# A change to a kernel

A Trainium2 kernel in raw Bass. Each change is traced through the code before it is run; then its result is given, and at the end why.

## The inputs

From the reference program:

~~~python
kernel_name = 'mk_flamingo_gated_d1_seqx_r4_cf50c5'
~~~

The reference program's inputs, by name, type and shape:

~~~text
x: float32 [8, 256, 512]
ctx_2048: float32 [8, 256, 512]
g_xattn: float32 [1]
g_ffn: float32 [1]
L0_xattn_Wq: float32 [512, 512]
L0_xattn_Wk: float32 [128, 512]
L0_xattn_Wv: float32 [128, 512]
L0_xattn_Wfc: float32 [512, 512]
L0_xattn_bfc: float32 [512]
L0_ffn_router_weight: float32 [8, 512]
L0_ffn_sh_gate: float32 [2048, 512]
L0_ffn_sh_up: float32 [2048, 512]
L0_ffn_sh_down: float32 [512, 2048]
L0_ffn_r_gate: float32 [256, 512]
L0_ffn_r_up: float32 [256, 512]
L0_ffn_r_down: float32 [512, 256]
~~~

## The kernel

This version passes the check below. Parts that the changes do not touch are left out, as marked.

~~~python
import numpy as np
import concourse.bass as bass
from concourse import mybir
from contextlib import ExitStack
B, S, D = 8, 256, 512
HEADS, GROUPS, DH = 32, 8, 16
SHARED, ROUTED, EXPERTS = 2048, 256, 8
P = 128
T = B * S
DC = D // P
BLOCK = 2 * S
BLOCKS = T // BLOCK
TILES = BLOCK // P
HC = P // DH
CHUNKS = HEADS // HC
STEPS = 2 * CHUNKS
RH = HEADS // GROUPS
KV = GROUPS * DH
UNITS = 8
# ... lines 20 to 23 left out
VW = 32
SC = 256
SECTIONS = (SHARED + ROUTED) // SC
IC = SC // P
GUW = DC * SC
SECW = 2 * GUW + IC * D
EPS = 1e-5
def build(nc, x, ctxT, wq, wk, wv, wfc, bfc, g_x, g_f, w_ffn, w_r, out):
# ... lines 32 to 35 left out
    with ExitStack() as ctx:
        def sem(name):
            return ctx.enter_context(nc.semaphore(name))
        def sb(name, shape, dt=f32, where=ctx):
            return where.enter_context(nc.sbuf_tensor(name, shape, dt))
# ... lines 41 to 45 left out
        mv = sb("mv", [P, 2, T // P, 2])
        rstd = sb("rstd", [P, 2, T // P])
        nmr = sb("nmr", [P, 2, T // P])
        power = sb("power", [P, T // P])
        stats = sb("stats", [P, T // P, 6])
        xn = sb("xn", [P, 4, D])
        wr_raw = sb("wr_raw", [P, DC * EXPERTS])
        wr = sb("wr", [P, DC, 32])
        att = ExitStack()
        wq_h = sb("wq_h", [P, DC, D], f32r, att)
        wq_l = sb("wq_l", [P, DC, D], f32r, att)
        wkv_h = sb("wkv_h", [P, 2, DC, KV], f32r, att)
        wkv_l = sb("wkv_l", [P, 2, DC, KV], f32r, att)
        xnT_h = sb("xnT_h", [P, DC, BLOCK], f32r, att)
# ... lines 60 to 77 stand in the diff
        tbias = sb("tbias", [P, D], f32, att)
# ... lines 79 to 101 stand in the diff
        hid = sb("hid", [P, IC, BLOCK])
        logT = sb("logT", [P, BLOCK])
        top = sb("top", [P, T // P, EXPERTS])
        comb = sb("comb", [P, 4, T // P])
        bank = [ctx.enter_context(nc.psum_tensor(f"bank{i}", [P, 512], f32)) for i in range(8)]
        SMB, STB, OTB, TPB, PJ = bank[0:2], bank[2:4], bank[4], bank[5], bank[6:8]
# ... lines 108 to 111 left out
        q_wr = [sem(f"q_wr{c}") for c in range(CHUNKS)]
        k_wr = sem("k_wr")
        q_rd = [sem(f"q_rd{c}") for c in range(CHUNKS)]
# ... lines 115 to 122 left out
        xn_ok, x_tr, x_hi, x_lo, xb_ok = sem("xn_ok"), sem("x_tr"), sem("x_hi"), sem("x_lo"), sem("xb_ok")
        q_pr, q_hi, q_lo = sem("q_pr"), sem("q_hi"), sem("q_lo")
        k_pr, k_hi, k_lo = sem("k_pr"), sem("k_hi"), sem("k_lo")
        v_cp, vt_tr, vt_cp = sem("v_cp"), sem("vt_tr"), sem("vt_cp")
        f_mm, f_add, ln2_one, ln2_ok = sem("f_mm"), sem("f_add"), sem("ln2_one"), sem("ln2_ok")
        sm_full, max_ok = sem("sm_full"), sem("max_ok")
        mt_tr, mt_cp = sem("mt_tr"), sem("mt_cp")
        st_full, exp_ok, pv_ok = sem("st_full"), sem("exp_ok"), sem("pv_ok")
        ob_ok, rden_ok, norm_ok, at_ok, a_hi, a_lo = (sem("ob_ok"), sem("rden_ok"), sem("norm_ok"), sem("at_ok"),
                                                      sem("a_hi"), sem("a_lo"))
        w_hi2, w_split, rs2_ok, nm2_ok = sem("w_hi2"), sem("w_split"), sem("rs2_ok"), sem("nm2_ok")
        xn2_ok, x2_tr, x2_hi, x2_lo = sem("xn2_ok"), sem("x2_tr"), sem("x2_hi"), sem("x2_lo")
        gu_full, silu_ok, hid_ok, h_hi, h_lo = sem("gu_full"), sem("silu_ok"), sem("hid_ok"), sem("h_hi"), sem("h_lo")
# ... lines 136 to 141 stand in the diff
            with eng.Fori(1, BLOCKS - 1) as t:
                body(t, False, False)
            body(BLOCKS - 1, False, True)
        def sections(eng, body):
            body(0, 0)
            with eng.Fori(0, (SECTIONS - 3) // 2) as i:
                body(2 * i + 1, 1)
                body(2 * i + 2, 0)
            body(SECTIONS - 2, 1)
            body(SECTIONS - 1, 0)
        @block.sync
        def _(sp):
# ... lines 154 to 159 left out
            def write_q_high(tb, oc):
                sp.wait_ge(q_hi, CHUNKS * tb + oc + 1)
                sp.dma_start(q_scr[0, tb, oc, :, :], r(qx_h[:, oc % 2, :])).then_inc(q_wr[oc], 16)
            def write_q_low(tb, oc):
                sp.wait_ge(q_lo, CHUNKS * tb + oc + 1)
                sp.dma_start(q_scr[1, tb, oc, :, :], r(qx_l[:, oc % 2, :])).then_inc(q_wr[oc], 16)
            def read_q(tb, bb, c, n, fresh):
                if not fresh:
                    sp.wait_ge(st_full, UNITS * n)
                sp.wait_ge(q_wr[c], 32 * (tb + 1))
                for row, part in ((0, 0), (DH, 0), (2 * DH, 1)):
                    src = q_scr[part, tb, c, :, bb * S:(bb + 1) * S].rearrange("(h d) q -> d h q", d=DH)
                    sp.dma_start(r(q_st[row:row + DH, c, :, :]), src).then_inc(q_rd[c], 16)
            def write_k(tb):
                sp.wait_ge(k_hi, tb + 1)
                sp.wait_ge(k_lo, tb + 1)
                sp.dma_start(k_scr[0, tb, :, :], r(kx_h[:, :])).then_inc(k_wr, 16)
                sp.dma_start(k_scr[1, tb, :, :], r(kx_l[:, :])).then_inc(k_wr, 16)
            def read_k(tb, bb):
                sp.wait_ge(k_wr, 32 * (tb + 1))
                for row, part in ((0, 0), (DH, 1), (2 * DH, 0)):
                    src = k_scr[part, tb, :, bb * S:(bb + 1) * S].rearrange("(g d) s -> d g s", d=DH)
                    sp.dma_start(r(k_st[row:row + DH, bb, :, :]), src).then_inc(k_rd[bb], 16)
            def put_max(n, slot):
                sp.wait_ge(mt_cp, n + 1)
                for qt in range(2):
                    sp.dma_start(r(q_st[MROW:MROW + 1, slot, :, qt * P:(qt + 1) * P]),
                                 r(mT[qt * HC:(qt + 1) * HC, :])).then_inc(m_rd, 16)
# ... lines 188 to 202 left out
            sp.dma_start(wfc_raw[:, :], wfc).then_inc(in_wfc, 16)
# ... lines 204 to 212 left out
            def body(t, first, last):
                for s in range(STEPS):
                    n = STEPS * t + s
                    if s == 0:
                        if not first:
                            sp.wait_ge(st_full, UNITS * n)
# ... lines 219 to 248 left out
                    elif s == 0:
                        sp.wait_ge(q_lo, CHUNKS * BLOCKS)
                        sp.wait_ge(k_lo, BLOCKS)
                        sp.wait_ge(v_cp, BLOCKS)
                        for sc in range(2):
                            sp.dma_start(w_raw[:, sc, :], w_ffn[sc, :, :]).then_inc(in_w[sc], 16)
            blocks(sp, body)
            def section(sc, par):
                if isinstance(sc, int) and sc + 2 >= SECTIONS:
                    return
                sp.wait_ge(w_split, sc + 1)
                sp.dma_start(w_raw[:, par, :], w_ffn[sc + 2, :, :]).then_inc(in_w[par], 16)
# ... lines 261 to 271 left out
        def _(pool):
# ... lines 273 to 287 left out
            for lot, (a, b) in enumerate(((0, TILES), (TILES, T // P))):
                pool.wait_ge(bn_two, b)
                root(0, a, b)
                pool.wait_ge(var_ok, lot + 1)
                g.tensor_tensor(rstd[:, 0, a:b], rstd[:, 0, a:b], power[:, 0:b - a], ALU.pow).then_inc(rs_ok, 1)
# ... lines 293 to 309 left out
            def split_w(sc, par):
                pool.wait_ge(in_w[par], 8 * (sc - par) + 16)
                if isinstance(sc, int) and sc == 0:
                    pool.wait_ge(q_lo, CHUNKS * BLOCKS)
                    pool.wait_ge(v_cp, BLOCKS)
                if isinstance(sc, int) and sc == 1:
                    pool.wait_ge(f_add, TILES * BLOCKS)
                    pool.wait_ge(a_lo, STEPS * BLOCKS)
                if not isinstance(sc, int) or sc >= 2:
                    pool.wait_ge(y_full, TILES * BLOCKS * (sc - 1))
                pool.sem_inc(passed)
                g.tensor_copy(w_h[par][:, :], w_raw[:, par, :]).then_inc(w_hi2, 1)
                pool.wait_ge(w_hi2, sc + 1)
# ... lines 323 to 326 left out
            for lot, (a, b) in enumerate(((0, 12), (12, 16))):
                pool.wait_ge(ln2_ok, b)
                root(1, a, b)
                pool.wait_ge(var_ok, lot + 3)
                g.tensor_tensor(rstd[:, 1, a:b], rstd[:, 1, a:b], power[:, 0:b - a], ALU.pow).then_inc(rs2_ok, 1)
# ... lines 332 to 337 left out
        def _(act):
            def copy(out, in_):
                return nc.scalar.activation(out, in_, ACT.Copy)
            def normalise(lot, i, slot):
                tile = xa[:, bass.ds(i, 1), :].rearrange("p a d -> p (a d)")
                return nc.scalar.activation(xn[:, slot, :], tile, ACT.Identity,
                                            bias=nmr[:, lot, bass.ds(i, 1)], scale=rstd[:, lot, bass.ds(i, 1)])
            def xn_tile(tb, j):
                if not (isinstance(tb, int) and tb == 0):
                    act.wait_ge(x_tr, TILES * (tb - 1) + j + 1)
                normalise(0, TILES * tb + j, j).then_inc(xn_ok, 1)
            def cx_high(tb, c):
# ... lines 350 to 352 left out
                copy(cx_h[:, c % 2, :], cx_raw[:, c % 2, :]).then_inc(cx_hi, 1)
            def x_high(tb, j):
                act.wait_ge(x_tr, TILES * tb + j + 1)
                if not (isinstance(tb, int) and tb == 0):
                    act.wait_ge(q_pr, CHUNKS * tb)
                copy(xnT_h[:, :, j * P:(j + 1) * P], PJ[j % 2][:, :].rearrange("p (c q) -> p c q", c=DC)).then_inc(x_hi, 1)
            def q_high(tb, oc):
                act.wait_ge(q_pr, CHUNKS * tb + oc + 1)
                if isinstance(tb, int) and tb == 0:
                    if oc >= 2:
                        act.wait_ge(q_wr[oc - 2], 32)
                else:
                    act.wait_ge(q_wr[(oc + 2) % 4], 32 * (tb + 1) if oc >= 2 else 32 * tb)
                copy(qx_h[:, oc % 2, :], PJ[(oc + 1) % 2][:, :]).then_inc(q_hi, 1)
            def k_high(tb):
# ... lines 368 to 370 left out
                copy(kx_h[:, :], PJ[0][:, :]).then_inc(k_hi, 1)
            def v_copy(tb):
# ... lines 373 to 375 left out
                copy(vT[:, :], PJ[1][:, :]).then_inc(v_cp, 1)
            def vt_copy(tb, bb):
                act.wait_ge(vt_tr, 2 * tb + bb + 1)
                if not (isinstance(tb, int) and tb == 0):
                    act.wait_ge(pv_ok, 4 * (STEPS * (tb - 1) + CHUNKS * (bb + 1)))
                copy(vals[:, bb, :, :, 0:DH],
                     PJ[(bb + 1) % 2][:, 0:S].rearrange("p (k g d) -> p k g d", k=S // P, g=GROUPS)).then_inc(vt_cp, 1)
            act.wait_ge(in_wkv, 32)
            copy(wkv_h[:, :, :, :].rearrange("p a c n -> p (a c n)"), wkv_raw).then_inc(w_hi, 1)
# ... lines 385 to 394 left out
            copy(wq_h[:, :, :].rearrange("p c n -> p (c n)"), wq_raw).then_inc(w_hi, 1)
# ... lines 396 to 405 left out
            copy(wfc_h[:, :, :].rearrange("p c n -> p (c n)"), wfc_raw[:, :]).then_inc(w_hi, 1)
            q_high(0, 2)
            q_high(0, 3)
            vt_copy(0, 0)
            act.wait_ge(nm_ok, 2)
            act.wait_ge(wfc_ok, 1)
            act.wait_ge(wq_ok, 1)
# ... lines 413 to 421 stand in the diff
                    n = STEPS * t + s
                    for u in range(UNITS):
                        p = u // 2
                        act.wait_ge(st_full, UNITS * n + u + 1)
                        if u % 2 == 0 and not (first and s == 0):
                            act.wait_ge(pv_ok, 4 * (n - 1) + p + 1)
                        nc.scalar.activation(probs[:, p, 2 * (u % 2):2 * (u % 2) + 2, :],
                                             STB[u % 2][:, :].rearrange("p (r q) -> p r q", r=2),
                                             ACT.Exp, scale=float(DH) ** -0.5).then_inc(exp_ok, 1)
                        if u == 4 and not (first and s == 0):
# ... lines 432 to 437 stand in the diff
                            xn_tile(nx, u)
                        if s == 0 and u in (2, 4):
                            x_high(nx, u // 2 - 1)
                        if s == 1 and u in (1, 3):
# ... lines 442 to 457 left out
                            q_high(nx, 2)
                        if s == 7 and u == 4:
                            q_high(nx, 3)
                        if s == 7 and u == 6:
# ... lines 462 to 477 stand in the diff
                    act.wait_ge(top_ok, T // P)
                    act.wait_ge(comb_ok, 1)
# ... lines 480 to 497 stand in the diff
                            act.wait_ge(y_full, TILES * (k - 1))
                        copy(hT_h[:, b % 2, ic, :], hid[:, ic, :]).then_inc(h_hi, 1)
            sections(act, section)
        @block.vector
        def _(dve):
            v = nc.vector
            def low(out, psum, high):
                return v.tensor_tensor(out, psum, high.bitcast(f32), ALU.subtract)
            def aggregate(lot, i, done):
                v.bn_aggr(mv[:, lot, i, :], stats[:, i, :]).then_inc(done, 1)
            def x_low(tb, j):
                dve.wait_ge(x_hi, TILES * tb + j + 1)
                sl = slice(j * P, (j + 1) * P)
                low(xnT_l[:, :, sl], PJ[j % 2][:, :].rearrange("p (c q) -> p c q", c=DC), xnT_h[:, :, sl]).then_inc(x_lo, 1)
            def q_low(tb, oc):
                dve.wait_ge(q_hi, CHUNKS * tb + oc + 1)
                low(qx_l[:, oc % 2, :], PJ[(oc + 1) % 2][:, :], qx_h[:, oc % 2, :]).then_inc(q_lo, 1)
            def k_low(tb):
                dve.wait_ge(k_hi, tb + 1)
                low(kx_l[:, :], PJ[0][:, :], kx_h[:, :]).then_inc(k_lo, 1)
            def maximum(n, u, par):
                qt, g2, half = u // 2 % 2, u // 4, u % 2
                dve.wait_ge(sm_full, UNITS * n + u + 1)
# ... lines 521 to 523 left out
                v.tensor_reduce(mcol[:, par, at:at + 2], SMB[u % 2][:, :].rearrange("p (r k) -> p r k", r=2),
                                AX.X, ALU.max).then_inc(max_ok, 1)
            def m_copy(n):
# ... lines 527 to 529 left out
                v.tensor_scalar(mT[:, :], TPB[0:16, 0:P], -1.0, None, ALU.mult).then_inc(mt_cp, 1)
            def tile_of(f):
                return xa[:, bass.ds(f, 1), :].rearrange("p a d -> p (a d)")
            def f_sum(t, bb, qt):
                f = TILES * t + 2 * bb + qt
                dve.wait_ge(f_mm, f + 1)
                dve.wait_ge(xb_ok, f + 1)
                v.scalar_tensor_tensor(tile_of(f), PJ[qt][:, :], tgx[:, :], tile_of(f), ALU.mult, ALU.add).then_inc(f_add, 1)
            def f_stats(t, bb, qt):
                f = TILES * t + 2 * bb + qt
                dve.wait_ge(f_add, f + 1)
                dve.wait_ge(bn_two, T // P)
                v.bn_stats(stats[:, bass.ds(f, 1), :].rearrange("p a k -> p (a k)"), tile_of(f)).then_inc(ln2_one, 1)
            def norm_rows(lot, a, b):
                dve.wait_ge(rs_ok, lot + 1)
                v.scalar_tensor_tensor(nmr[:, 0, a:b], mv[:, 0, a:b, 0], -1.0, rstd[:, 0, a:b],
                                       ALU.mult, ALU.mult).then_inc(nm_ok, 1)
# ... lines 547 to 553 left out
            def cx_low(c):
                dve.wait_ge(cx_hi, c + 1)
                low(cx_l[:, c % 2, :], cx_raw[:, c % 2, :], cx_h[:, c % 2, :]).then_inc(cx_split, 1)
            v.memset(k_st[0:ST, :, :, :].bitcast(f32), 1.0).then_inc(consts, 1)
# ... lines 558 to 576 left out
            v.tensor_scalar(tbias[:, :], tbias[:, :], tgx[:, :], None, ALU.mult).then_inc(tb_ok, 1)
# ... lines 578 to 581 left out
            v.tensor_tensor(wfc_l[:, :, :].rearrange("p c n -> p (c n)"), wfc_raw[:, :],
                            wfc_h[:, :, :].rearrange("p c n -> p (c n)").bitcast(f32),
                            ALU.subtract).then_inc(wfc_ok, 1)
            for u in range(UNITS):
# ... lines 586 to 588 left out
            statistics(3)
            for u in range(UNITS):
                maximum(1, u, 1)
            norm_rows(1, TILES, T // P)
# ... lines 593 to 601 stand in the diff
            def inverse(n):
                dve.wait_ge(ob_ok, n + 1)
                v.reciprocal(rden[:, :], oB[:, :, DH]).then_inc(rden_ok, 1)
            def divide(n):
                dve.wait_ge(rden_ok, n + 1)
                v.tensor_tensor(oN[:, :, :].rearrange("p b (g d) -> p g b d", g=2),
                                oB[:, :, 0:DH].rearrange("p (g b) d -> p g b d", g=2),
                                rden[:, :].rearrange("p (g b) -> p g b", g=2).unsqueeze(3).to_broadcast([P, 2, S // VW, DH]),
                                ALU.mult).then_inc(norm_ok, 1)
                dve.wait_ge(norm_ok, n + 1)
                if not (isinstance(n, int) and n == 0):
                    dve.wait_ge(a_lo, n)
                v.transpose(aT[:, :], oN[:, :, :].rearrange("p b w -> p (b w)")).then_inc(at_ok, 1)
            def body(t, first, last):
                nx = t + 1
                for s in range(STEPS):
                    n = STEPS * t + s
                    prev = not (first and s == 0)
                    for u in range(UNITS):
                        if not last or s + 2 < STEPS:
# ... lines 622 to 628 left out
                        if prev:
                            if u == 1:
                                o_turn(n - 1)
                            if u == 2:
                                inverse(n - 1)
# ... lines 634 to 650 stand in the diff
                            x_low(nx, 1)
                        if s == 1 and u == 6:
                            x_low(nx, 2)
                        if s == 2 and u == 0:
# ... lines 655 to 659 left out
                    if last and s == 3:
                        dve.wait_ge(ln2_one, TILES * t)
                        for i in range(TILES * t):
                            aggregate(1, i, ln2_ok)
            blocks(dve, body)
            N = STEPS * BLOCKS
# ... lines 666 to 689 stand in the diff
                    dve.wait_ge(y_full, TILES * k + j + 1)
# ... lines 691 to 701 stand in the diff
                dve.wait_ge(top_ok, T // P)
                v.tensor_tensor(comb[:, 0, :], top[:, :, 1], top[:, :, 0], ALU.subtract).then_inc(comb_ok, 1)
            def weights():
                dve.wait_ge(e_ok, 1)
# ... lines 706 to 709 left out
                v.tensor_tensor(comb[:, 1, :], comb[:, 1, :], comb[:, 3, :], ALU.mult).then_inc(comb_ok, 1)
                dve.wait_ge(comb_ok, 4)
                v.tensor_tensor(comb[:, 2, :], comb[:, 1, :], comb[:, 3, :], ALU.add).then_inc(comb_ok, 1)
                dve.wait_ge(comb_ok, 5)
                v.tensor_scalar(comb[:, 0, :], comb[:, 2, :], tgf[:, :], None, ALU.mult).then_inc(comb_ok, 1)
                dve.wait_ge(comb_ok, 6)
# ... lines 716 to 739 stand in the diff
                if isinstance(sc, int) and sc == SECTIONS - 1:
                    weights()
                section(sc, par)
            sections(dve, section_w)
# ... lines 744 to 749 stand in the diff
                return mm(out, a_h, b_h, start=False, stop=stop)
            def tr(out, in_):
                return nc.tensor.transpose(out, in_, ident[:, :])
            def x_job(tb, j):
                pe.wait_ge(xn_ok, TILES * tb + j + 1)
                for c in range(DC):
                    last = tr(PJ[j % 2][:, c * P:(c + 1) * P], xn[:, j, c * P:(c + 1) * P])
                last.then_inc(x_tr, 1)
            def q_part(tb, oc, c):
                if c == 0:
                    pe.wait_ge(x_lo, TILES * (tb + 1))
                w = slice(oc * P, (oc + 1) * P)
                last = three(PJ[(oc + 1) % 2][:, :], wq_h[:, c, w], wq_l[:, c, w], xnT_h[:, c, :], xnT_l[:, c, :],
# ... lines 763 to 765 left out
            def kv_part(tb, a, c):
                pe.wait_ge(cx_split, DC * tb + c + 1)
                last = three(PJ[a][:, :], wkv_h[:, a, c, :], wkv_l[:, a, c, :], cx_h[:, c % 2, :], cx_l[:, c % 2, :],
# ... lines 769 to 771 left out
                elif c == DC - 1:
                    last.then_inc(k_pr, 1)
            def vt_job(tb, bb):
                pe.wait_ge(v_cp, tb + 1)
# ... lines 776 to 786 stand in the diff
            def sm_unit(n, u, bb, c):
                qt, g2, half = u // 2 % 2, u // 4, u % 2
                if not (isinstance(n, int) and n == 0 and u < 2):
                    pe.wait_ge(max_ok, UNITS * n + u - 1)
                for j in range(2):
                    last = mm(SMB[u % 2][:, j * S:(j + 1) * S], q_st[0:SM, c, g2 * RH + half * 2 + j, qt * P:(qt + 1) * P],
                              k_st[0:SM, bb, 2 * c + g2, :], start=True, stop=True)
                last.then_inc(sm_full, 1)
            def st_unit(n, u, bb, c):
                g2, kt, half = u // 4, u // 2 % 2, u % 2
                if not (isinstance(n, int) and n == 0 and u < 2):
                    pe.wait_ge(exp_ok, UNITS * n + u - 1)
                h = g2 * RH + half * 2
                mm(STB[u % 2][:, :], k_st[0:ST, bb, 2 * c + g2, kt * P:(kt + 1) * P], q_st[0:ST, c, h:h + 2, :],
                   start=True, stop=True).then_inc(st_full, 1)
            def pv_unit(n, p, bb, c):
                g2, kt = p // 2, p % 2
                pe.wait_ge(exp_ok, UNITS * n + 2 * p + 2)
                if p == 0 and not (isinstance(n, int) and n == 0):
                    pe.wait_ge(ob_ok, n)
                for r in range(RH):
                    last = mm(OTB[32 * r:32 * r + VW, g2 * S:(g2 + 1) * S], vals[:, bb, kt, 2 * c + g2, :],
                              probs[:, p, r, :], start=kt == 0, stop=kt == 1)
                last.then_inc(pv_ok, 1)
# ... lines 811 to 816 stand in the diff
                kv_part(0, 0, c)
                kv_part(0, 1, c)
            for j, (done, count) in enumerate(((k_lo, 1), (v_cp, 1), (x_lo, 1), (x_lo, 2))):
                pe.wait_ge(done, count)
                x_job(0, j)
            pe.wait_ge(wq_ok, 1)
            def q_job(oc):
                if oc >= 2:
                    pe.wait_ge(q_lo, oc - 1)
                for c in range(DC):
                    q_part(0, oc, c)
# ... lines 828 to 842 left out
            def body(t, first, last):
                nx = t + 1
                for s in range(STEPS):
                    n = STEPS * t + s
                    bb, c = s // CHUNKS, s % CHUNKS
# ... lines 848 to 851 left out
                    for u in range(UNITS):
# ... lines 853 to 862 left out
                        if u == 3 and c == 0:
                            pe.wait_ge(vt_cp, 2 * t + bb + 1)
                        if u in (3, 5, 7):
                            pv_unit(n, u // 2 - 1, bb, c)
                        if u == 2 and (not last or s + 1 < STEPS):
                            pe.wait_ge(mt_cp, n + 1)
                            mt_job(n + 1, (s + 1) % 2)
                        part = u % 4
                        if s == 0 and not last:
                            if u == 1:
                                pe.wait_ge(q_lo, CHUNKS * t + 4)
                                x_job(nx, 0)
                            if u == 3:
                                pe.wait_ge(vt_cp, 2 * t + 1)
                                x_job(nx, 1)
                        if s == 0 and u >= 4 and not first:
                            if u == 4 and last:
                                pe.wait_ge(q_lo, CHUNKS * t + 4)
# ... lines 881 to 883 left out
                        if s == 1 and u < 4 and not first:
                            if u == 0 and last:
                                pe.wait_ge(vt_cp, 2 * t + 1)
# ... lines 887 to 889 left out
                        if s == 1 and u in (4, 6) and not last:
                            if first:
                                pe.wait_ge(x_lo, TILES * nx + u // 2 - 1)
                            else:
                                pe.wait_ge(f_add, TILES * t + u // 2 - 3)
                            x_job(nx, u // 2)
                        if s == 2 and u == 1:
                            if last:
                                pe.wait_ge(f_add, TILES * t - 1)
# ... lines 899 to 901 left out
                        if s == 2 and u >= 4 and not last:
                            q_part(nx, 0, part)
                        if s == 3 and not last:
                            if u == 0:
                                pe.wait_ge(vt_cp, 2 * t + 2)
# ... lines 907 to 924 stand in the diff
                            q_part(nx, 1, part)
                        if s == 6 and u < 4 and not last:
                            if u == 0:
                                pe.wait_ge(f_add, TILES * t + 2)
                            q_part(nx, 2, part)
                        if s == 7 and u < 4 and not last:
                            if u == 0:
                                pe.wait_ge(q_lo, CHUNKS * nx + 2)
                            q_part(nx, 3, part)
                        if s == 7 and u == 5 and not last:
# ... lines 935 to 961 stand in the diff
                tok = slice(b * BLOCK, (b + 1) * BLOCK)
                for o, bk in ((0, G[ic]), (GUW, U[ic])):
                    for c in range(DC):
                        w = slice(o + c * SC + ic * P, o + c * SC + (ic + 1) * P)
                        last = three(bk[:, :], w_h[par][:, w], w_l[par][:, w], x2T_h[:, c, tok], x2T_l[:, c, tok],
                                     c == 0, c == DC - 1)
                last.then_inc(gu_full, 1)
# ... lines 969 to 976 stand in the diff
                    for ic in range(IC):
                        w = slice(2 * GUW + ic * D, 2 * GUW + (ic + 1) * D)
# ... lines 979 to 1014 stand in the diff
def kernel(**inputs):
    import concourse.bacc as bacc
    from concourse.bass_utils import run_bass_kernel_spmd
    def arr(name):
        return np.asarray(inputs[name])
    def rows(w):
        return np.ascontiguousarray(w.T.reshape(w.shape[1] // P, P, w.shape[0]).transpose(1, 0, 2)).reshape(P, -1)
# ... lines 1022 to 1045 left out
~~~

## The check

Each version is built for the chip and then run in the instruction-level simulator with its race detector on. The run must end, and the outputs must be finite and agree with the reference within bounds. A version can fail by a data race, a semaphore race, a deadlock, NaN or inf, wrong values, a read of memory that it has not written, or a refusal by the build. The simulator fills memory that was never written with NaN and refuses most reads of bytes that still belong to an earlier tile.

## Change 1, to the kernel above

~~~diff
--- before.py
+++ after.py
@@ -60,18 +60,23 @@
         xnT_l = sb("xnT_l", [P, DC, BLOCK], f32r, att)
         cx_h = sb("cx_h", [P, 2, BLOCK], f32r, att)
         cx_l = sb("cx_l", [P, 2, BLOCK], f32r, att)
+        vT = sb("vT", [P, BLOCK], f32, att)
+        qx_h = sb("qx_h", [P, 2, BLOCK], f32r, att)
+        kx_h = sb("kx_h", [P, BLOCK], f32r, att)
+        kx_l = sb("kx_l", [P, BLOCK], f32r, att)
+        qx_l = sb("qx_l", [P, 2, BLOCK], f32r, att)
         cx_raw = sb("cx_raw", [P, 2, BLOCK], f32, att)
+        q_st = sb("q_st", [P, CHUNKS, HC, S], f32r, att)
+        k_st = sb("k_st", [P, 2, GROUPS, S], f32r, att)
         wfc_h = sb("wfc_h", [P, DC, D], f32r, att)
         wfc_l = sb("wfc_l", [P, DC, D], f32r, att)
-        qx_h = sb("qx_h", [P, 2, BLOCK], f32r, att)
-        qx_l = sb("qx_l", [P, 2, BLOCK], f32r, att)
-        kx_h = sb("kx_h", [P, BLOCK], f32r, att)
-        kx_l = sb("kx_l", [P, BLOCK], f32r, att)
-        vT = sb("vT", [P, BLOCK], f32, att)
+        early = ExitStack()
+        wfc_raw = sb("wfc_raw", [P, DC * D], f32, early)
+        early.close()
+        aT_h = sb("aT_h", [P, DC, S], f32r, att)
+        aT_l = sb("aT_l", [P, DC, S], f32r, att)
+        probs = sb("probs", [P, 4, RH, S], f32, att)
         vals = sb("vals", [P, 2, S // P, GROUPS, VW], f32, att)
-        q_st = sb("q_st", [P, CHUNKS, HC, S], f32r, att)
-        k_st = sb("k_st", [P, 2, GROUPS, S], f32r, att)
-        probs = sb("probs", [P, 4, RH, S], f32, att)
         oB = sb("oB", [P, 2 * S // VW, VW], f32, att)
         oN = sb("oN", [P, S // VW, 2 * DH], f32, att)
         aT = sb("aT", [P, S], f32, att)
@@ -79,23 +84,22 @@
         mcol = sb("mcol", [P, 2, 16], f32, att)
         mT = sb("mT", [16, P], f32r, att)
         rden = sb("rden", [P, 16], f32, att)
-        early = ExitStack()
-        wfc_raw = sb("wfc_raw", [P, DC * D], f32, early)
-        early.close()
-        aT_h = sb("aT_h", [P, DC, S], f32r, att)
-        aT_l = sb("aT_l", [P, DC, S], f32r, att)
         att.close()
+        def a_split(high, last_batch):
+            if last_batch:
+                part = qx_h if high else qx_l
+                return part[:, :, :].rearrange("p a (b q) -> p (a b) q", q=S)
+            return aT_h if high else aT_l
         pflat = probs[:, :, :, :].rearrange("p a r s -> p (a r s)")
         wq_raw, wkv_raw = pflat[:, 0:DC * D], pflat[:, DC * D:DC * D + 2 * DC * KV]
         w_raw = sb("w_raw", [P, 2, SECW])
-        w_h = [None, None]
-        w_l = [None, None]
-        w_h[0] = sb("w_h0", [P, SECW], f32r)
-        w_l[0] = sb("w_l0", [P, SECW], f32r)
-        w_h[1] = sb("w_h1", [P, SECW], f32r)
-        w_l[1] = sb("w_l1", [P, SECW], f32r)
+        w_h0 = sb("w_h0", [P, SECW], f32r)
+        w_l0 = sb("w_l0", [P, SECW], f32r)
         x2T_h = sb("x2T_h", [P, DC, T], f32r)
         x2T_l = sb("x2T_l", [P, DC, T], f32r)
+        w_h1 = sb("w_h1", [P, SECW], f32r)
+        w_l1 = sb("w_l1", [P, SECW], f32r)
+        w_h, w_l = (w_h0, w_h1), (w_l0, w_l1)
         hT_h = sb("hT_h", [P, 2, IC, BLOCK], f32r)
         hT_l = sb("hT_l", [P, 2, IC, BLOCK], f32r)
         silu = sb("silu", [P, IC, BLOCK])
@@ -136,6 +140,8 @@
         y_full, acc_ok = sem("y_full"), sem("acc_ok")
         wr_ok, lg_mm, lg_cp, lg_tr, top_ok, comb_ok, e_ok, small = (sem("wr_ok"), sem("lg_mm"), sem("lg_cp"), sem("lg_tr"),
                                                                     sem("top_ok"), sem("comb_ok"), sem("e_ok"), sem("small"))
+        def x2_bank(i):
+            return bank[i] if i < TILES else bank[4 + i % 4]
         block = ctx.enter_context(nc.Block())
         def blocks(eng, body):
             body(0, True, False)
@@ -413,9 +419,21 @@
             act.wait_ge(wkv_ok, 1)
             def a_high(n, c, batch):
                 act.wait_ge(at_ok, n + 1)
-                if not (isinstance(batch, int) and batch == 0):
+                last_batch = isinstance(batch, int) and batch == B - 1
+                if last_batch:
+                    for oc in (2, 3):
+                        act.wait_ge(q_wr[oc], 32 * BLOCKS)
+                elif not (isinstance(batch, int) and batch == 0):
                     act.wait_ge(f_mm, 2 * batch)
-                copy(aT_h[:, c, :], aT[:, :]).then_inc(a_hi, 1)
+                copy(a_split(True, last_batch)[:, c, :], aT[:, :]).then_inc(a_hi, 1)
+            def x2_tile(i):
+                if i == 0 or i == 12:
+                    act.wait_ge(nm2_ok, 1 if i == 0 else 2)
+                if i < TILES:
+                    act.wait_ge(x_tr, T // P - TILES + i + 1)
+                else:
+                    act.wait_ge(x2_tr, i - TILES + 1)
+                normalise(1, i, i % 4).then_inc(xn2_ok, 1)
             def body(t, first, last):
                 nx = t + 1
                 for s in range(STEPS):
@@ -432,6 +450,8 @@
                             a_high(n - 1, (s - 1) % CHUNKS, 2 * t + (s - 1) // CHUNKS)
                         if s == 2 and u == 2:
                             vt_copy(t, 1)
+                        if last and s in (6, 7) and u in (3, 6):
+                            x2_tile(2 * (s - 6) + u // 6)
                         if last:
                             continue
                         if s == 0 and u < 2:
@@ -462,16 +482,12 @@
                             vt_copy(nx, 0)
             blocks(act, body)
             a_high(STEPS * BLOCKS - 1, CHUNKS - 1, B - 1)
-            def x2_tile(i):
-                if i == 0 or i == 12:
-                    act.wait_ge(nm2_ok, 1 if i == 0 else 2)
-                if i >= 4:
-                    act.wait_ge(x2_tr, i - 3)
-                normalise(1, i, i % 4).then_inc(xn2_ok, 1)
             def x2_high(i):
                 act.wait_ge(x2_tr, i + 1)
                 copy(x2T_h[:, :, i * P:(i + 1) * P],
-                     bank[4 + i % 4][:, :].rearrange("p (c q) -> p c q", c=DC)).then_inc(x2_hi, 1)
+                     x2_bank(i)[:, :].rearrange("p (c q) -> p c q", c=DC)).then_inc(x2_hi, 1)
+            for i in range(TILES):
+                x2_high(i)
             def section(sc, par):
                 head = isinstance(sc, int) and sc == 0
                 if isinstance(sc, int) and sc == SECTIONS - 1:
@@ -480,18 +496,17 @@
                     nc.scalar.activation(comb[:, 1, :], comb[:, 0, :], ACT.Exp).then_inc(e_ok, 1)
                 for b in range(BLOCKS):
                     k = BLOCKS * sc + b
-                    if head:
-                        x2_tile(TILES * b)
-                        x2_tile(TILES * b + 1)
-                        for j in range(TILES):
-                            x2_high(TILES * b + j)
-                            if j < 2:
-                                x2_tile(TILES * b + j + 2)
+                    ahead = range(TILES * (b + 1), TILES * (b + 2)) if head and b + 1 < BLOCKS else ()
+                    for i in ahead:
+                        x2_tile(i)
                     for ic in range(IC):
                         act.wait_ge(gu_full, IC * k + ic + 1)
                         if not (head and b == 0):
                             act.wait_ge(hid_ok, IC * (k - 1) + ic + 1)
                         nc.scalar.activation(silu[:, ic, :], bank[2 * ic][:, :], ACT.Silu).then_inc(silu_ok, 1)
+                        if ic == 0:
+                            for i in ahead:
+                                x2_high(i)
                     for ic in range(IC):
                         act.wait_ge(hid_ok, IC * k + ic + 1)
                         if not (head and b < 2):
@@ -593,9 +608,13 @@
             v.memset(wr[:, :, :], 0.0).then_inc(wr_ok, 1)
             dve.wait_ge(wr_ok, 1)
             v.tensor_copy(wr[:, :, 0:EXPERTS], wr_raw[:, :].rearrange("p (c e) -> p c e", c=DC)).then_inc(wr_ok, 1)
-            def a_low(n, c):
+            def a_low(n, c, last_batch):
                 dve.wait_ge(a_hi, n + 1)
-                low(aT_l[:, c, :], aT[:, :], aT_h[:, c, :]).then_inc(a_lo, 1)
+                low(a_split(False, last_batch)[:, c, :], aT[:, :], a_split(True, last_batch)[:, c, :]).then_inc(a_lo, 1)
+            def norm2_rows(lot, a, b):
+                dve.wait_ge(rs2_ok, lot + 1)
+                v.scalar_tensor_tensor(nmr[:, 1, a:b], mv[:, 1, a:b, 0], -1.0, rstd[:, 1, a:b],
+                                       ALU.mult, ALU.mult).then_inc(nm2_ok, 1)
             def o_turn(n):
                 dve.wait_ge(pv_ok, 4 * n + 4)
                 v.transpose(oB[:, :, :].rearrange("p b w -> p (b w)"), OTB[:, :]).then_inc(ob_ok, 1)
@@ -634,17 +653,21 @@
                             if u == 3:
                                 divide(n - 1)
                             if u == 5:
-                                a_low(n - 1, (s - 1) % CHUNKS)
+                                a_low(n - 1, (s - 1) % CHUNKS, last and s > CHUNKS)
                         if u == 2 and (not last or s + 1 < STEPS):
                             m_copy(n + 1)
                         if s == 1 and u in (0, 5) and not first:
                             f_sum(t - 1, 1, u // 5)
                         if s in (2, 3) and u == 5 and not first:
                             f_stats(t - 1, 1, s - 2)
-                        if s == 5 and u in (0, 5):
+                        if s == 5 and u in (0, 5) and not last:
                             f_sum(t, 0, u // 5)
+                        if last and s in (6, 7) and u == 0:
+                            f_sum(t, 0, s - 6)
                         if s == 7 and u in (1, 4):
                             f_stats(t, 0, u // 4)
+                        if last and s == 5 and u == 7:
+                            norm2_rows(0, 0, 12)
                         if last:
                             continue
                         if s == 0 and u == 5:
@@ -666,24 +689,22 @@
             o_turn(N - 1)
             inverse(N - 1)
             divide(N - 1)
-            a_low(N - 1, CHUNKS - 1)
-            for i, (a, b) in enumerate(((0, 12), (12, 16))):
-                if i:
-                    f_sum(BLOCKS - 1, 1, 0)
-                    f_sum(BLOCKS - 1, 1, 1)
-                    f_stats(BLOCKS - 1, 1, 0)
-                    f_stats(BLOCKS - 1, 1, 1)
-                    dve.wait_ge(ln2_one, T // P)
-                    for i2 in range(a, b):
-                        aggregate(1, i2, ln2_ok)
-                dve.wait_ge(rs2_ok, i + 1)
-                v.scalar_tensor_tensor(nmr[:, 1, a:b], mv[:, 1, a:b, 0], -1.0, rstd[:, 1, a:b],
-                                       ALU.mult, ALU.mult).then_inc(nm2_ok, 1)
+            a_low(N - 1, CHUNKS - 1, True)
+            f_sum(BLOCKS - 1, 1, 0)
+            f_sum(BLOCKS - 1, 1, 1)
+            f_stats(BLOCKS - 1, 1, 0)
+            f_stats(BLOCKS - 1, 1, 1)
+            dve.wait_ge(ln2_one, T // P)
+            for i in range(12, T // P):
+                aggregate(1, i, ln2_ok)
             def x2_low(i):
                 sl = slice(i * P, (i + 1) * P)
                 dve.wait_ge(x2_hi, i + 1)
-                low(x2T_l[:, :, sl], bank[4 + i % 4][:, :].rearrange("p (c q) -> p c q", c=DC),
+                low(x2T_l[:, :, sl], x2_bank(i)[:, :].rearrange("p (c q) -> p c q", c=DC),
                     x2T_h[:, :, sl]).then_inc(x2_lo, 1)
+            for i in range(TILES):
+                x2_low(i)
+            norm2_rows(1, 12, T // P)
             def accumulate(k, b, routed):
                 for j in range(TILES):
                     i = TILES * b + j
@@ -691,11 +712,12 @@
                     scale = comb[:, 0, i:i + 1] if routed else tgf[:, :]
                     v.scalar_tensor_tensor(xa[:, i, :], bank[4 + j][:, :], scale, xa[:, i, :],
                                            ALU.mult, ALU.add).then_inc(acc_ok, 1)
-            def router():
+            def logits():
                 dve.wait_ge(lg_mm, 1)
-                v.tensor_copy(logT[:, :], bank[0][:, :]).then_inc(lg_cp, 1)
+                v.tensor_copy(logT[:, :], bank[4][:, :]).then_inc(lg_cp, 1)
+            def top_two():
                 dve.wait_ge(lg_tr, 1)
-                lg = bank[1][:, :].rearrange("p (j b e) -> p j b e", j=TILES, b=BLOCKS)
+                lg = bank[5][:, :].rearrange("p (j b e) -> p j b e", j=TILES, b=BLOCKS)
                 for b in range(BLOCKS):
                     for j in range(TILES):
                         v.max(top[:, TILES * b + j, :], lg[:, j, b, 0:EXPERTS]).then_inc(top_ok, 1)
@@ -716,24 +738,27 @@
             def section(sc, par):
                 head = isinstance(sc, int) and sc == 0
                 tail = isinstance(sc, int) and sc == SECTIONS - 1
-                if isinstance(sc, int) and sc == SECTIONS - 2:
-                    router()
+                routing = isinstance(sc, int) and sc == SECTIONS - 2
                 for b in range(BLOCKS):
                     k = BLOCKS * sc + b
-                    if head:
-                        for j in range(TILES):
-                            x2_low(TILES * b + j)
                     for ic in range(IC):
                         dve.wait_ge(silu_ok, IC * k + ic + 1)
                         if not (head and b == 0):
                             dve.wait_ge(h_lo, IC * (k - 1) + ic + 1)
                         v.tensor_tensor(hid[:, ic, :], bank[2 * ic + 1][:, :], silu[:, ic, :], ALU.mult).then_inc(hid_ok, 1)
+                        if ic == 0 and head and b + 1 < BLOCKS:
+                            for i in range(TILES * (b + 1), TILES * (b + 2)):
+                                x2_low(i)
+                        if ic == 0 and routing and b == 1:
+                            top_two()
                     for ic in range(IC):
                         dve.wait_ge(h_hi, IC * k + ic + 1)
                         v.tensor_tensor(hT_l[:, b % 2, ic, :], hid[:, ic, :], hT_h[:, b % 2, ic, :].bitcast(f32),
                                         ALU.subtract).then_inc(h_lo, 1)
                     if not (head and b == 0):
                         accumulate(k - 1, (b - 1) % BLOCKS, tail and b > 0)
+                    if routing and b == 0:
+                        logits()
                 if tail:
                     accumulate(BLOCKS * SECTIONS - 1, BLOCKS - 1, True)
             def section_w(sc, par):
@@ -744,6 +769,7 @@
         @block.tensor
         def _(pe):
             mm = nc.tensor.matmul
+            N = STEPS * BLOCKS
             def three(out, a_h, a_l, b_h, b_l, start, stop):
                 mm(out, a_h, b_l, start=start, stop=False)
                 mm(out, a_l, b_h, start=False, stop=False)
@@ -776,11 +802,11 @@
                 for kt in range(S // P):
                     last = tr(PJ[(bb + 1) % 2][:, kt * P:(kt + 1) * P], vT[:, bb * S + kt * P:bb * S + (kt + 1) * P])
                 last.then_inc(vt_tr, 1)
-            def f_part(t, bb, qt, c):
+            def f_part(t, bb, qt, c, last_batch=False):
                 if qt == 0:
                     pe.wait_ge(a_lo, STEPS * t + CHUNKS * bb + c + 1)
                 w = slice(qt * P, (qt + 1) * P)
-                last = three(PJ[qt][:, :], aT_h[:, c, w], aT_l[:, c, w], wfc_h[:, c, :], wfc_l[:, c, :],
+                last = three(PJ[qt][:, :], a_split(True, last_batch)[:, c, w], a_split(False, last_batch)[:, c, w], wfc_h[:, c, :], wfc_l[:, c, :],
                              c == 0, c == DC - 1)
                 if c == DC - 1:
                     last.then_inc(f_mm, 1)
@@ -811,6 +837,22 @@
             def mt_job(n, par):
                 pe.wait_ge(max_ok, UNITS * n + UNITS)
                 tr(TPB[0:16, 0:P], mcol[:, par, :]).then_inc(mt_tr, 1)
+            def x2_job(i):
+                pe.wait_ge(xn2_ok, i + 1)
+                if i < 2:
+                    pe.wait_ge(max_ok, UNITS * N)
+                elif i < 4:
+                    pe.wait_ge(exp_ok, UNITS * N)
+                elif i < 2 * TILES:
+                    for done, count in ((ob_ok, N), (mt_cp, N), (f_add, T // P))[max(0, min(i - 4, 2)):min(i - 4, 2) + 1]:
+                        pe.wait_ge(done, count)
+                elif i < 3 * TILES:
+                    pe.wait_ge(x2_lo, i - TILES + 1)
+                else:
+                    pe.wait_ge(acc_ok, i - 3 * TILES + 1)
+                for c in range(DC):
+                    last = tr(x2_bank(i)[:, c * P:(c + 1) * P], xn[:, i % 4, c * P:(c + 1) * P])
+                last.then_inc(x2_tr, 1)
             pe.wait_ge(ident_ok, 1)
             pe.wait_ge(wkv_ok, 1)
             for c in range(DC):
@@ -907,18 +949,26 @@
                             if u == 1:
                                 pe.wait_ge(q_lo, CHUNKS * nx + 1)
                             kv_part(nx, u % 2, u // 2)
-                        if s == 4 and u >= 4:
-                            if u == 4 and last:
-                                pe.wait_ge(vt_cp, 2 * t + 2)
-                            if u == 4 and not last:
+                        if s == 4 and u >= 4 and not last:
+                            if u == 4:
                                 pe.wait_ge(k_lo, nx + 1)
                             f_part(t, 0, 0, part)
-                        if s == 5 and u < 4:
-                            if u == 0 and last:
-                                pe.wait_ge(f_add, TILES * t)
-                            if u == 0 and not last:
+                        if s == 5 and u < 4 and not last:
+                            if u == 0:
                                 pe.wait_ge(v_cp, nx + 1)
                             f_part(t, 0, 1, part)
+                        if s in (5, 6) and u % 2 == 0 and last:
+                            if u == 0 and s == 5:
+                                pe.wait_ge(vt_cp, 2 * t + 2)
+                            if u == 0 and s == 6:
+                                pe.wait_ge(f_add, TILES * t)
+                            f_part(t, 0, s - 5, u // 2)
+                        if s == 7 and last and u in (2, 4, 7):
+                            if u == 2:
+                                pe.wait_ge(f_add, TILES * t + 1)
+                            f_part(t, 1, 0, u // 3, True)
+                        if s == 7 and last and u in (3, 6):
+                            x2_job(u // 6)
                         if s == 5 and u >= 4 and not last:
                             if u == 4:
                                 pe.wait_ge(f_add, TILES * t + 1)
@@ -935,27 +985,14 @@
                             pe.wait_ge(q_lo, CHUNKS * nx + 3)
                             vt_job(nx, 0)
             blocks(pe, body)
-            N = STEPS * BLOCKS
             pv_unit(N - 1, 3, 1, CHUNKS - 1)
-            for qt in range(2):
-                pe.wait_ge(f_add, TILES * BLOCKS - 2 - 1 + qt)
-                for c in range(DC):
-                    f_part(BLOCKS - 1, 1, qt, c)
+            x2_job(2)
+            x2_job(3)
+            f_part(BLOCKS - 1, 1, 0, CHUNKS - 1, True)
+            pe.wait_ge(f_add, T // P - 2)
+            for c in range(DC):
+                f_part(BLOCKS - 1, 1, 1, c, True)
             G, U, Y = bank[0:4:2], bank[1:4:2], bank[4:8]
-            def x2_job(i):
-                pe.wait_ge(xn2_ok, i + 1)
-                if i < TILES:
-                    if i == 0:
-                        pe.wait_ge(f_add, TILES * BLOCKS)
-                        pe.wait_ge(ob_ok, N)
-                        pe.wait_ge(a_lo, N)
-                elif i < 2 * TILES:
-                    pe.wait_ge(x2_lo, i - TILES + 1)
-                else:
-                    pe.wait_ge(acc_ok, i - 2 * TILES + 1)
-                for c in range(DC):
-                    last = tr(Y[i % 4][:, c * P:(c + 1) * P], xn[:, i % 4, c * P:(c + 1) * P])
-                last.then_inc(x2_tr, 1)
             def gate_up(k, b, par, ic, free):
                 if free:
                     pe.wait_ge(hid_ok, IC * (k - 1) + ic + 1)
@@ -969,8 +1006,8 @@
             def down(k, b, par, head):
                 pe.wait_ge(h_lo, IC * (k + 1))
                 for j in range(TILES):
-                    if head and b < 3:
-                        pe.wait_ge(x2_lo, TILES * (b + 1) + j + 1)
+                    if head and b < 2:
+                        pe.wait_ge(x2_lo, TILES * (b + 2) + j + 1)
                     else:
                         pe.wait_ge(acc_ok, TILES * (k - 1) + j + 1)
                     tok = slice(j * P, (j + 1) * P)
@@ -979,36 +1016,45 @@
                         last = three(Y[j][:, :], hT_h[:, b % 2, ic, tok], hT_l[:, b % 2, ic, tok],
                                      w_h[par][:, w], w_l[par][:, w], ic == 0, ic == IC - 1)
                     last.then_inc(y_full, 1)
-            def router():
-                pe.wait_ge(hid_ok, IC * BLOCKS * (SECTIONS - 2) - 1)
+            def logits(k):
                 pe.wait_ge(wr_ok, 2)
+                pe.wait_ge(acc_ok, TILES * k + 1)
                 for c in range(DC):
                     for part in (x2T_l, x2T_h):
                         for b in range(BLOCKS):
-                            last = mm(bank[0][32 * b:32 * b + 32, :], wr[:, c, :],
+                            last = mm(bank[4][32 * b:32 * b + 32, :], wr[:, c, :],
                                       part[:, c, b * BLOCK:(b + 1) * BLOCK].bitcast(f32),
                                       start=c == 0 and part is x2T_l, stop=c == DC - 1 and part is x2T_h)
                 last.then_inc(lg_mm, 1)
+            def logits_turn(k):
                 pe.wait_ge(lg_cp, 1)
+                pe.wait_ge(acc_ok, TILES * k + 2)
                 for j in range(TILES):
-                    last = tr(bank[1][:, j * P:(j + 1) * P], logT[:, j * P:(j + 1) * P])
+                    last = tr(bank[5][:, j * P:(j + 1) * P], logT[:, j * P:(j + 1) * P])
                 last.then_inc(lg_tr, 1)
-                pe.wait_ge(top_ok, T // P)
             def section(sc, par):
                 head = isinstance(sc, int) and sc == 0
-                if isinstance(sc, int) and sc == SECTIONS - 2:
-                    router()
+                routing = isinstance(sc, int) and sc == SECTIONS - 2
+                if head:
+                    pe.wait_ge(x2_lo, TILES)
                 pe.wait_ge(w_split, sc + 1)
                 for b in range(BLOCKS):
                     k = BLOCKS * sc + b
-                    if head:
-                        for j in range(TILES):
-                            x2_job(TILES * b + j)
+                    if head and b > 0:
                         pe.wait_ge(x2_lo, TILES * (b + 1))
                     for ic in range(IC):
                         gate_up(k, b, par, ic, not (head and b == 0))
+                        if ic == 0 and head and b + 1 < BLOCKS:
+                            for i in range(TILES * (b + 1), TILES * (b + 2)):
+                                x2_job(i)
+                        if ic == 0 and routing and b == 1:
+                            logits_turn(k - 2)
+                    if routing and b == 1:
+                        pe.wait_ge(top_ok, T // P)
                     if not (head and b == 0):
                         down(k - 1, (b - 1) % BLOCKS, par if b else 1 - par, head)
+                    if routing and b == 0:
+                        logits(k - 1)
             sections(pe, section)
             down(BLOCKS * SECTIONS - 1, BLOCKS - 1, 0, False)
 _OUT = (B, S, D)
~~~

### Trace

1. Hunks in order.
 - Allocation: reorders the `att` buffers and moves `w_h1`/`w_l1` behind `x2T_l`. `a_split` sends the last batch's attention split to `qx_h`/`qx_l`.
 - `x2_bank`: tiles 0-3 use banks 0-3, later tiles banks 4-7.
 - ACT: `a_high` waits `q_wr` for batch 7. `x2_tile` 0-3 move into steps 6 and 7 of the last block, and tiles 4-15 run one block ahead in section 0.
 - DVE: `a_low` gains an argument. `norm2_rows(0,0,12)` moves to step 5, two `f_sum` calls move, and the router splits into `logits` and `top_two` on banks 4 and 5.
 - PE: `f_part` is respread over steps 5-7, `x2_job` gets new waits, `down` now tests `b < 2`, and the router is split.

2. Aliasing, in bytes from the start of `att`.
 - Old use: `wq`/`wkv` 0-24576, `xnT` to 40960, `cx_h`/`cx_l` to 49152, `vT` to 51200, `qx_h` to 55296, `kx_h` to 57344, `kx_l` to 59392, `qx_l` to 63488, `cx_raw` to 67584, `q_st` to 100352, `k_st` to 116736, `wfc_h`/`wfc_l` to 133120, `aT_h`/`aT_l` to 141312, `probs` to 157696, `vals` to 161792, `oB` to 163840, `oN` to 164864, `aT` to 165888.
 - New use: `w_raw` 0-24576, `w_h0`/`w_l0` to 49152, `x2T_h` to 81920, `x2T_l` to 114688, `w_h1`/`w_l1` to 139264, `hT_h`/`hT_l` to 155648, `silu` to 159744, `hid` to 163840, `logT` to 165888.
 - The same buffers are allocated in both versions, so the totals do not grow. `wfc_raw` sits at 133120-141312, exactly under `aT_h`/`aT_l`. ACT passes `act.wait_ge(wfc_ok, 1)` before any `a_high`, so that overlap closes.

3. Do early x2 tiles 0-3 destroy live attention data? With a row pitch of 8192 per c, `x2T_h` tiles 0-3 cover 49152-51200 (`vT`), 57344-59392 (`kx_l`), 65536-67584 (`cx_raw`) and 73728-75776 (`q_st` chunk 0). They miss `qx_h` and `qx_l`, which hold batch 7's split until the last `f_part`. `x2T_l` tiles 0-3 cover `q_st` chunks 1-3, heads 6-7, and `k_st` half 0. ACT issues `x2_high(0)` after all its exps, which waited for `st_full` up to 8N, so every `q_st` read is complete. `x2_low` waits `x2_hi`. `kx_l` was read by a DMA whose `k_wr` leads through `read_k`. Closed.

4. Tiles 4-7 land on `qx_h` first half (51200-53248) and `qx_l` first half (59392-61440). Their `x2_job` stands behind all `f_part` calls on PE. The Trainium skill's TensorE page says matmuls start and complete in program order, so `x2_tr` covers those reads. Tiles 8-15 follow.

5. Is `qx` free for batch 7? `a_high` waits `q_wr[2]` and `q_wr[3]` at 32*4 = 128. Each block adds 16 for the high and 16 for the low write, so 128 is the full count. Slot 0 was last used by oc 2 and slot 1 by oc 3. DVE's `a_low` waits `a_hi` and inherits this. The two sides agree: ACT batch is 2*3+(s-1)//4 = 7 for s = 5, 6, 7, and DVE passes `last and s > CHUNKS`. The view regroups [2,512] into [4,256], which is contiguous. Batch 6 stays in `aT_h` and waits `f_mm` 12. Legal and consistent.

6. Weights. `w_h1`/`w_l1` cover the tail of `k_st`, `wfc_*`, `aT_h` and part of `aT_l`. `split_w(1)` waits `f_add` 16 and `a_lo` 32 (8 steps times 4 blocks). All `f_part` and `st_unit` reads are before that. `w_h0`/`w_l0` still cover only `xnT` and `cx`, guarded by `q_lo` 16 and `v_cp` 4. `hT`, `silu` and `hid` cover the rest of `aT_l`, `probs`, `vals` and `oB`, and their first writes follow `gu_full`, after all `f_part` calls and pv matmuls. DVE's own `oB` reads are waited on through `rden_ok` and `norm_ok`.

7. Last block on PE, t = 3. Step 5, u = 0, 2, 4, 6 run `f_part(3,0,0,c)` into `PJ[0]` after `vt_cp` 8. Step 6 does the same for `PJ[1]` after `f_add` 12. DVE sums f = 12 at step 6 u 0 (`f_mm` 13, given at PE step 5 u 6) and f = 13 at step 7 u 0. PE step 7 u = 2, 4, 7 gives c = 0, 1, 2 of batch 7 after `f_add` 13, with c = 3 after the loop. `PJ[1]` is reused after `f_add` 14. At u = 7 the wait for `a_lo` 31 is met by DVE step 7 u 5, which needs from PE only work issued before u = 7. No cycle shows.

8. Can the early normalisation deadlock? DVE aggregates 12 tiles at the end of step 3, so `ln2_ok` = 12. Pool then gives `rs2_ok` 1, DVE at step 5 u 7 gives `nm2_ok` 1, and ACT at step 6 u 3 runs `x2_tile(0)`. The slot wait is `x_tr` 13+i, complete since block 2. PE consumes at step 7 u 3. Part of Pool's program before this loop is left out; the printed chain goes forwards only. For `f_stats` at step 7, f = 12 and 13 have their `f_add` already.

9. PSUM for x2. Tiles 0, 1 wait `max_ok` 8N (banks 0, 1); tiles 2, 3 wait `exp_ok` 8N (banks 2, 3). For i = 4, 5, 6, 7 the slice picks `ob_ok` N, `mt_cp` N, `f_add` 16, `f_add` 16: one correct release per bank 4, 5, 6, 7. The head's `x2_lo` 4 releases banks 0-3 to `gate_up`. Tiles 8-11 wait `x2_lo` 5-8.

10. Section 0 by trips. b = 1: after x2 8-11, `down(0,0)` waits `x2_lo` 9-12, so the banks are read. b = 2: x2 12-15 waits `acc_ok` 1-4 from `accumulate(0)`, which DVE issued at the end of b = 1; `down(1,1)` waits `x2_lo` 13-16. b = 3: `down(2,2)` waits `acc_ok` 5-8. ACT's `x2_tile` 12 waits `nm2_ok` 2, produced before DVE enters the section. On ACT `x2_high` follows silu ic 0, and PE issues the matching `x2_job` after `gate_up` ic 0, so the orders match. DVE issues `x2_low` after hid ic 0, also matching. Each bank cycle closes.

11. Router, section 7. At b = 0, PE runs `down(27)` then `logits(27)` with `acc_ok` 109: bank 4 has been accumulated. DVE runs `accumulate(27)` then copies bank 4. At b = 1, `logits_turn(27)` waits `lg_cp` and `acc_ok` 110, so bank 5 is free; PE waits `top_ok` 16 before `down(28)`. DVE's `top_two` follows hid ic 0, whose silu needs only `gate_up` ic 0, which precedes the transposes. The four `start` matmuls write separate 32-partition quadrants, which the Trainium skill's PSUM page treats as independent zero regions. The closing `down` calls have both banks back.

12. Weighing. The riskiest new access is the ACT write of batch 7's split into `qx_h`, closed by `act.wait_ge(q_wr[oc], 32 * BLOCKS)`. Next is the early `x2T` write over `q_st`, closed by ACT's own `st_full` waits. No race, cycle or illegal operand was found. The remaining doubt is Pool's unseen order before `rs2_ok`. The forecast is that the version passes.

Verdict before the run: it passes the check (chance of passing: 86 in 100).

### Result

The version passed the check.

## Why change 1 passed

A near version failed with a data race:

~~~text
RaceCondition: Single-core race (core 0)
READ(qx_l) without proper synchronization with prior op WRITE(x2T_h) which is Activation instruction #379, but this READ is only synchronized with Activation instructions through #377.
Prior Instruction I-1842 : ACT Activation wait:S[x2_tr]>=2 out=[dt.float32r@x2T_h_set+128:[[8192, 128], [2048, 4], [1, 128]]] in=[dt.float32@bank1_set:[[512, 128], [1, 512]], 0, 1, 0] func=ActivationFunctionType.Copy  update:S[x2_hi]++1
[cut]
~~~

From that version to this one:

~~~diff
--- before.py
+++ after.py
@@ -61,10 +61,10 @@
         cx_h = sb("cx_h", [P, 2, BLOCK], f32r, att)
         cx_l = sb("cx_l", [P, 2, BLOCK], f32r, att)
-        cx_raw = sb("cx_raw", [P, 2, BLOCK], f32, att)
+        vT = sb("vT", [P, BLOCK], f32, att)
         qx_h = sb("qx_h", [P, 2, BLOCK], f32r, att)
-        qx_l = sb("qx_l", [P, 2, BLOCK], f32r, att)
         kx_h = sb("kx_h", [P, BLOCK], f32r, att)
         kx_l = sb("kx_l", [P, BLOCK], f32r, att)
-        vT = sb("vT", [P, BLOCK], f32, att)
+        qx_l = sb("qx_l", [P, 2, BLOCK], f32r, att)
+        cx_raw = sb("cx_raw", [P, 2, BLOCK], f32, att)
         q_st = sb("q_st", [P, CHUNKS, HC, S], f32r, att)
         k_st = sb("k_st", [P, 2, GROUPS, S], f32r, att)
~~~

The place most easily broken is `x2_high` for tiles 0-3. ACT issues it while PE still has `f_part(BLOCKS - 1, 1, 1, c, True)` to run on `qx_h` and `qx_l`, and PE waits there only for `f_add`. What keeps it right is placement: counted from the start of `att`, `x2T_h` begins at byte 49152 with 8192 bytes per c, so tiles 0-3 fill 49152-51200, 57344-59392, 65536-67584 and 73728-75776. In the printed order `vT`, `kx_l`, the second half of `cx_raw` and a part of `q_st` lie there; `qx_h` (51200-55296) and `qx_l` (59392-63488) are missed.

In the near version `cx_raw`, `qx_h`, `qx_l` came first, which puts `qx_l` at 57344-61440. The message's write, `x2T_h_set+128` from `bank1` after `x2_tr` 2, is tile 1. Its c = 1 part fills 57856-58368, which is the second half of `qx_l` chunk 0. The reader is likely `f_part` with qt = 1, c = 0, since qt = 0 reads the other half before. The diff moves `vT` to the front and `qx_l` behind `kx_l`. The rule, that a read overlapping an earlier write must be synchronised with it, comes from the message; the overlap comes from the code.

On a chip. No chip run of this version is shown, and a pass in the simulator leaves that open.

The trace in hindsight. The forecast was right. Step 3 decided it: it laid tiles 0-3 over the new order and found that "They miss `qx_h` and `qx_l`", the exact point on which the near version failed. Step 4 closes tiles 4-7 by PE program order. Step 12 ranks the `a_high` write into `qx_h` as riskiest, while the near version's run points to the `x2T_h` placement treated in step 3. Step 8 rests in part on left-out Pool lines; the pass settles that doubt for the simulator only.

To carry over. When work is moved earlier so that it writes a buffer aliasing an older scope, lay each written slice, with its row pitch, over the old buffers in bytes, and check that whatever later instructions still read lies outside those slices or is ordered before the write.
